# A change to a kernel

A Trainium2 kernel in Tile for eight cores. Each change is traced through the code before it is run; then its result is given, and at the end why.

## The inputs

From the reference program:

~~~python
kernel_name = 'mk_decoder_preln_d1_seqx_r8_5b6403'
~~~

The reference program's inputs, by name, type and shape, before any split over the cores:

~~~text
x: bfloat16 [32, 128, 128]
ctx_1024: bfloat16 [32, 77, 128]
L0_attn_Wq: bfloat16 [128, 128]
L0_attn_bq: bfloat16 [128]
L0_attn_Wk: bfloat16 [128, 128]
L0_attn_bk: bfloat16 [128]
L0_attn_Wv: bfloat16 [128, 128]
L0_attn_bv: bfloat16 [128]
L0_attn_Wp: bfloat16 [128, 128]
L0_attn_bp: bfloat16 [128]
L0_xattn_Wq: bfloat16 [128, 128]
L0_xattn_bq: bfloat16 [128]
L0_xattn_Wk: bfloat16 [128, 128]
L0_xattn_bk: bfloat16 [128]
L0_xattn_Wv: bfloat16 [128, 128]
L0_xattn_bv: bfloat16 [128]
L0_xattn_Wo: bfloat16 [128, 128]
L0_xattn_bo: bfloat16 [128]
L0_ffn_Wg: bfloat16 [128, 8]
L0_ffn_bg: bfloat16 [8]
L0_ffn_W1: bfloat16 [8, 128, 512]
L0_ffn_b1: bfloat16 [8, 512]
L0_ffn_W2: bfloat16 [8, 512, 128]
L0_ffn_b2: bfloat16 [8, 128]
L0_ffn_gamma: bfloat16 [128]
L0_ffn_beta: bfloat16 [128]
~~~

## The kernel

This version passes the check below.

~~~python
import numpy as np
import ml_dtypes
from contextlib import ExitStack
from concourse import bass, mybir
from concourse.libnrt import (
    PhysicalAddress,
    get_dma_mask_from_physical,
    logical_to_physical_core_id,
)
BF = mybir.dt.bfloat16
F32 = mybir.dt.float32
ACT = mybir.ActivationFunctionType
OP = mybir.AluOpType
AX = mybir.AxisListType
ET = mybir.EngineType
SHARD = ("core_a", "core_b", "hbm")
PSUM = bass.MemoryType.PSUM
NK = 77
VW = 56
SC = float(1.0 / np.sqrt(8.0))
def input_shard_spec():
    return {"x": (SHARD, None, None), "ctx_1024": (SHARD, None, None)}
def _consts():
    d = np.arange(128)
    inv = 1.0 / 10000.0 ** (np.arange(0, 8, 2, dtype=np.float32) / 8)
    fr = np.arange(128, dtype=np.float32)[None, :] * inv[(d % 8) // 2][:, None]
    cos = np.cos(fr)
    sin = np.sin(fr) * np.where(d % 2 == 0, -1.0, 1.0)[:, None]
    f32 = np.concatenate([cos, sin], axis=1).astype(np.float32)
    mask = np.zeros((128, 4, 128), np.float32)
    for j in range(4):
        mask[(d % 32) // 8 == j, j, :] = 1.0
    bf = np.concatenate([np.eye(128, dtype=np.float32), mask.reshape(128, 512)], axis=1)
    return f32, bf.astype(ml_dtypes.bfloat16)
def kernel(tc, ins, outs):
    nc = tc.nc
    out = outs[0]
    f32c, bfc = _consts()
    d_f32 = nc.inline_tensor(f32c, name="c_f32")
    d_bf = nc.inline_tensor(bfc, name="c_bf")
    P = lambda s: "L0_" + s
    with ExitStack() as ctx:
        cpool = ctx.enter_context(tc.tile_pool(name="const", bufs=1))
        wk = ctx.enter_context(tc.tile_pool(name="work", bufs=2))
        hp = ctx.enter_context(tc.tile_pool(name="hid", bufs=3))
        ps_s = ctx.enter_context(tc.tile_pool(name="ps_s", bufs=2, space=PSUM))
        ps_m = ctx.enter_context(tc.tile_pool(name="ps_m", bufs=3, space=PSUM))
        ps_w = ctx.enter_context(tc.tile_pool(name="ps_w", bufs=1, space=PSUM))
        ctx.enter_context(tc.manual_schedule())
        def ct(name, shape, dt=BF):
            return cpool.tile(shape, dt, name=name)
        def mps(shape, dt=F32):
            return ps_m.tile(shape, dt, name="mp", tag="mp")
        sp = nc.sync
        xb = ct("xb", [128, 4, 128])
        cb = ct("cb", [128, 640])
        cf = ct("cf", [128, 256], F32)
        ident = cb[:, 0:128]
        mask4 = cb[:, 128:640].rearrange("p (j t) -> p j t", j=4)
        cosT, sinT = cf[:, 0:128], cf[:, 128:256]
        ones = ct("ones", [128, 256])
        nc.vector.memset(ones[:], 1.0)
        nhalf = ct("nhalf", [128, 2], F32)
        nc.vector.memset(nhalf[:], -0.5)
        eps = ct("eps", [128, 1], F32)
        nc.vector.memset(eps[:], 1e-5)
        rows = ct("rows", [128, 10, 128])
        BQ, BK, BQS, BKS, BV, BP, CQ, CK, CV, CO = range(10)
        nc.gpsimd.memset(rows[:], 0.0)
        xv = ins["x"][:, :, :].rearrange("b t d -> t b d")
        sp.dma_start(out=xb[:, 0:2, :], in_=xv[:, 0:2, :])
        sp.dma_start(out=xb[:, 2:4, :], in_=xv[:, 2:4, :])
        sp.dma_start(out=cb[:], in_=d_bf[:, :])
        def loadw(name, key, eng=sp):
            t = ct(name, [128, 128])
            eng.dma_start(out=t[:], in_=ins[P(key)][:, :])
            return t
        def loadrow(i, key, eng=sp):
            eng.dma_start(out=rows[0:1, i, :], in_=ins[P(key)][None, :])
        wq = loadw("wq", "attn_Wq")
        wkk = loadw("wk", "attn_Wk")
        loadrow(BQ, "attn_bq")
        loadrow(BK, "attn_bk")
        sp.dma_start(out=cf[:], in_=d_f32[:, :])
        wv = loadw("wv", "attn_Wv")
        loadrow(BV, "attn_bv")
        cx = ct("cx", [NK, 4, 128])
        sp.dma_start(out=cx[:], in_=ins["ctx_1024"][:, :, :].rearrange("b k d -> k b d"))
        w2r = ct("w2r", [128, 4, 128])
        WK2, WV2, WQ2, WO2 = range(4)
        def loadx(i, key):
            sp.dma_start(out=w2r[:, i, :], in_=ins[P("xattn_" + key)][:, :])
        loadx(WK2, "Wk")
        loadx(WV2, "Wv")
        loadx(WQ2, "Wq")
        loadx(WO2, "Wo")
        loadrow(CK, "xattn_bk")
        loadrow(CV, "xattn_bv")
        wp = loadw("wp", "attn_Wp")
        loadrow(BP, "attn_bp")
        loadrow(CQ, "xattn_bq")
        loadrow(CO, "xattn_bo")
        xp = ct("xp", [128, 2, 2, 128])
        for p in range(2):
            sp.dma_start(
                out=xp[:, p],
                in_=ins["x"][2 * p : 2 * p + 2, :, :].flatten().rearrange("(t i d) -> t i d", i=2, d=128),
            )
        w1 = ct("w1", [128, 8, 512])
        wl = ct("wl", [128, 8, 512])
        wg = ct("wg", [128, 8])
        wgl = ct("wgl", [128, 8])
        w2 = ct("w2", [128, 8, 4, 128])
        b2 = ct("b2", [128, 2, 128])
        gam = ct("gam", [128, 128])
        bet = ct("bet", [128, 128])
        nc.gpsimd.memset(b2[:], 0.0)
        W1 = ins[P("ffn_W1")]
        sp.dma_start(out=wg[0:127, :], in_=ins[P("ffn_Wg")][0:127, :])
        sp.dma_start(out=wg[127:128, :], in_=ins[P("ffn_bg")][None, :])
        sp.dma_start(out=wgl[:], in_=ins[P("ffn_Wg")][127:128, :].to_broadcast([128, 8]))
        sp.dma_start(out=w1[0:127, :, :], in_=W1[:, 0:127, :].rearrange("e d h -> d e h"))
        sp.dma_start(out=w1[127:128, :, :], in_=ins[P("ffn_b1")][:, :].unsqueeze(0))
        sp.dma_start(
            out=wl[:], in_=W1[:, 127:128, :].rearrange("e o h -> o e h").to_broadcast([128, 8, 512])
        )
        sp.dma_start(
            out=w2[:], in_=ins[P("ffn_W2")][:, :, :].rearrange("e (c p) d -> p e c d", p=128)
        )
        for b in range(2):
            sp.dma_start(out=b2[8 * b : 8 * b + 8, b, :], in_=ins[P("ffn_b2")][:, :])
        sp.dma_start(out=gam[:], in_=ins[P("ffn_gamma")][None, :].to_broadcast([128, 128]))
        sp.dma_start(out=bet[:], in_=ins[P("ffn_beta")][None, :].to_broadcast([128, 128]))
        onesp = ct("onesp", [128, VW])
        nc.gpsimd.memset(onesp[:], 0.0)
        nc.gpsimd.memset(onesp[:, 24:32], 1.0)
        va = ct("va", [128, 4, 16, VW])
        vx = ct("vx", [NK, 4, 16, VW])
        for p in range(2):
            nc.vector.memset(va[:, 2 * p : 2 * p + 2], 0.0)
        xhb = [ct(f"xhb{p}", [128, 2, 128]) for p in range(2)]
        cbb = [ct(f"cbb{p}", [128, 128]) for p in range(2)]
        every = [ct(f"every{p}", [128, 8, 2, 128]) for p in range(2)]
        wsw = ct("wsw", [128, 2, 128])
        def swap(copy, dst, src):
            o = dst.rearrange("p (c s) -> p c s", s=2)
            v = src.rearrange("p (c s) -> p c s", s=2)
            copy(out=o[:, :, 0], in_=v[:, :, 1])
            copy(out=o[:, :, 1], in_=v[:, :, 0])
        def ln_moments(srcs, mv=None):
            n = len(srcs)
            st = wk.tile([128, n, 6], F32, name="st", tag=f"st{n}")
            if mv is None:
                mv = wk.tile([128, n, 2], F32, name="mv", tag=f"mv{n}", bufs=4)
            for i, src in enumerate(srcs):
                nc.vector.bn_stats(out=st[:, i, :], in_=src)
            for i in range(n):
                nc.vector.bn_aggr(out=mv[:, i, :], in_=st[:, i, :])
            return mv
        def ln_stats(srcs, into=None):
            n = len(srcs)
            mv = ln_moments(srcs, into and into[0])
            ve = wk.tile([128, n], F32, name="ve", tag=f"ve{n}")
            nc.vector.tensor_scalar(
                out=ve[:].unsqueeze(2), in0=mv[:, :, 1:2], scalar1=1e-5, scalar2=None, op0=OP.add
            )
            rs = into[1] if into else wk.tile([128, n], F32, name="rs", tag=f"rs{n}", bufs=4)
            nc.gpsimd.tensor_tensor(out=rs[:], in0=ve[:], in1=nhalf[:, 0:n], op=OP.pow)
            return mv, rs
        def ln_apply(dst, src, mv, rs, i=0):
            nc.vector.tensor_scalar(
                out=dst,
                in0=src,
                scalar1=mv[:, i, 0:1],
                scalar2=rs[:, i : i + 1],
                op0=OP.subtract,
                op1=OP.mult,
            )
        def turn(shape, dt=F32):
            return ps_w.tile(shape, dt, name="wps", tag="wps")
        wps = turn([128, 512])
        def warm(n, rhs=None):
            rhs = cb[:, 0:512] if rhs is None else rhs
            w = rhs.shape[-1]
            for _ in range(n):
                nc.tensor.matmul(wps[:, 512 - w : 512], ones[:, 0:128], rhs, start=True, stop=True)
        flat = lambda t: t.rearrange("p b t -> p (b t)")
        pself = [[ct(f"ps{b}{h}", [128, 8, 128]) for h in range(2)] for b in range(4)]
        pcross = [[ct(f"pc{b}{h}", [NK, 8, 128]) for h in range(2)] for b in range(4)]
        xhT = [ct(f"xhT{p}", [128, 2, 128]) for p in range(2)]
        comb = [ct(f"comb{p}", [128, 2, 8], F32) for p in range(2)]
        acc = [ct(f"acc{p}", [128, 2, 128], F32) for p in range(2)]
        xbt = [ct(f"xbt{p}", [128, 2, 128], F32) for p in range(2)]
        xh = [ct(f"xh{p}", [128, 2, 128], F32) for p in range(2)]
        q2m = [ct(f"q2m{b}", [128, 4, 128]) for b in range(4)]
        xn = [ct(f"xn{p}", [128, 2, 128]) for p in range(2)]
        xt = [ct(f"xt{p}", [128, 2, 128]) for p in range(2)]
        n2 = [ct(f"n2{b}", [128, 128]) for b in range(4)]
        t2 = [ct(f"t2{b}", [128, 128]) for b in range(4)]
        qk = ct("qk", [128, 2, 512])
        qm = ct("qm", [128, 4, 4, 128])
        def ln1(p):
            src = [xb[:, 2 * p + b, :] for b in range(2)]
            mv = ln_moments(src)
            lv = wk.tile([128, 2], F32, name="lv", tag="lv")
            nc.scalar.activation(out=lv[:].unsqueeze(2), in_=mv[:, :, 1:2], func=ACT.Ln, bias=eps[:])
            rs = wk.tile([128, 2], F32, name="rs", tag="rs2", bufs=4)
            nc.scalar.activation(out=rs[:], in_=lv[:], func=ACT.Exp, scale=-0.5)
            sts1[p] = src, mv, rs
        def ln1_apply(p):
            src, mv, rs = sts1[p]
            for b in range(2):
                ln_apply(xn[p][:, b, :], src[b], mv, rs, b)
        def tr1(p):
            pt = mps([128, 2, 128], BF)
            for b in range(2):
                nc.tensor.transpose(pt[:, b, :], xn[p][:, b, :], ident)
            nc.scalar.copy(out=xt[p][:], in_=pt[:])
        def proj(p):
            if p == 0:
                pq = ps_s.tile([128, 4, 256], F32, name="pq", tag="s")
                qs = [pq[:, i, :] for i in range(4)]
                halves = [pq[:, 0:2, :], pq[:, 2:4, :]]
            else:
                halves = [mps([128, 2, 256]) for _ in range(2)]
                qs = [h[:, i, :] for h in halves for i in range(2)]
            for i, (w, r) in enumerate(
                ((wq[:], BQ), (wkk[:], BK), (wsw[:, 0, :], BQS), (wsw[:, 1, :], BKS))
            ):
                nc.tensor.matmul(qs[i], rows[:, r, :], ones[:], start=True, stop=False)
                nc.tensor.matmul(qs[i], w, flat(xt[p][:]), start=False, stop=True)
            return halves
        def rope(p, pq, bs):
            n = len(bs)
            sl = slice(128 * bs[0], 128 * bs[-1] + 128)
            ta = wk.tile([128, 2, n, 128], BF, name="ta", tag=f"ta{n}")
            tb = wk.tile([128, 2, n, 128], BF, name="tb", tag=f"tb{n}")
            for t, i, cs in ((ta, 0, cosT), (tb, 1, sinT)):
                nc.vector.tensor_tensor(
                    out=t[:],
                    in0=pq[i][:, :, sl].rearrange("p i (b t) -> p i b t", b=n),
                    in1=cs.unsqueeze(1).unsqueeze(1).to_broadcast([128, 2, n, 128]),
                    op=OP.mult,
                )
            nc.vector.tensor_tensor(
                out=qk[:, :, 256 * p + sl.start : 256 * p + sl.stop], in0=ta[:].rearrange("p i b t -> p i (b t)"),
                in1=tb[:].rearrange("p i b t -> p i (b t)"), op=OP.add,
            )
            for b in bs:
                nc.vector.tensor_tensor(
                    out=qm[:, 2 * p + b],
                    in0=qk[:, 0:1, 256 * p + 128 * b : 256 * p + 128 * b + 128].to_broadcast([128, 4, 128]),
                    in1=mask4,
                    op=OP.mult,
                )
        def vself(p):
            pv = mps([128, 2, 128])
            for b in range(2):
                nc.tensor.matmul(pv[:, b, :], ones[:, 0:128], rows[:, BV, :], start=True, stop=False)
                nc.tensor.matmul(pv[:, b, :], xt[p][:, b, :], wv[:], start=False, stop=True)
            for b in range(2):
                nc.scalar.copy(out=va[:, 2 * p + b, :, 24:32], in_=pv[:, b, :].rearrange("p (h d) -> p h d", d=8))
        stile = {}
        def smm(i, hf):
            b = i % 4
            if i < 4:
                n, keys, q = 128, qk[:, 1, 128 * b : 128 * b + 128], qm[:, b]
            else:
                n, keys, q = NK, kx[:, b, :], q2m[b][:]
            s = ps_s.tile([128, 2, 512], F32, name="s", tag="s")
            for gg in range(2):
                g = 2 * hf + gg
                nc.tensor.matmul(
                    s[0:n, gg, :],
                    keys[32 * g : 32 * g + 32, :],
                    q[32 * g : 32 * g + 32, :, :].rearrange("p j t -> p (j t)"),
                    start=True,
                    stop=True,
                )
            stile[i, hf] = (s, n)
        def sexp(i, hf):
            s, n = stile.pop((i, hf))
            nc.scalar.activation(
                out=(pself if i < 4 else pcross)[i % 4][hf][:].rearrange("p h t -> p (h t)"),
                in_=s[0:n].rearrange("p a t -> p (a t)"),
                func=ACT.Exp,
                scale=SC,
            )
        def values(po, n, probs, vals):
            for j in range(4):
                for g in range(4):
                    h = 4 * g + j
                    lo = 24 - 8 * j
                    nc.tensor.matmul(
                        po[32 * g : 32 * g + 32, :],
                        onesp[0:n, lo : lo + 32] if vals is None else vals[:, h, lo : lo + 32],
                        probs[h // 8][:, h % 8, :],
                        start=j == 0,
                        stop=j == 3,
                    )
        ots = ct("ots", [128, 4, 128])
        otc = ct("otc", [128, 4, 128])
        sts = [None] * 8
        sts1 = {}
        po = {}
        def fill(ap, n):
            w = ap.shape[-1]
            for _ in range(n):
                nc.tensor.matmul(ap, ones[:, 0:128], cb[:, 0:w], start=True, stop=True)
        def dens(i):
            if i not in po:
                po[i] = mps([128, 2, 128])
            values(po[i][:, 1], 128 if i < 4 else NK, (pself if i < 4 else pcross)[i % 4], None)
        def vals(i):
            b = i % 4
            pv[i] = po[i][:, 0] if i < 7 else mps([128, 128])[:]
            if i < 4:
                values(pv[i], 128, pself[b], va[:, b])
            else:
                values(pv[i], NK, pcross[b], vx[:, b])
        span = ct("span", [128, 2, 8], F32)
        def norm_ln(i):
            lds[i] = wk.tile([128, 128], F32, name="ld", tag="ld")
            nc.scalar.activation(out=lds[i][:], in_=po[i][:, 1], func=ACT.Ln)
        def norm_exp(i):
            rcs[i] = wk.tile([128, 128], F32, name="rc", tag="rc")
            nc.scalar.activation(out=rcs[i][:], in_=lds.pop(i)[:], func=ACT.Exp, scale=-1.0)
        def norm_mul(i):
            ot = ots if i < 4 else otc
            nc.vector.tensor_tensor(out=ot[:, i % 4, :], in0=pv.pop(i), in1=rcs.pop(i)[:], op=OP.mult)
        def spans(i):
            o = po.pop(i) if i < 7 else po[i]
            for k, op in ((0, OP.max), (1, OP.min)):
                nc.vector.tensor_reduce(out=span[:, k, i : i + 1], in_=o[:, 1], axis=AX.X, op=op)
        def x1(i):
            if i not in xps:
                xps[i] = mps([128, 128])
            x = xps[i]
            nc.tensor.matmul(x[:], ident, xb[:, i, :], start=True, stop=False)
            nc.tensor.matmul(x[:], ones[:, 0:128], rows[:, BP, :], start=False, stop=False)
            nc.tensor.matmul(x[:], ots[:, i, :], wp[:], start=False, stop=True)
            sts[i] = ln_stats([x[:]])
        def x2(p, again=False):
            x = xps[4 + p] = wps[:, 256 * p : 256 * p + 256].rearrange("t (i d) -> t i d", i=2)
            for i in range(2):
                nc.tensor.matmul(x[:, i, :], ident, xp[:, p, i, :], start=True, stop=False)
                for bias in (BP, CO):
                    nc.tensor.matmul(x[:, i, :], ones[:, 0:128], rows[:, bias, :], start=False, stop=False)
                for o, w in ((ots, wp[:]), (otc, w2t[:, WO2, :])):
                    nc.tensor.matmul(
                        x[:, i, :], flat(o[:, 2 * p : 2 * p + 2])[:, i::2], w, start=False, stop=o is otc
                    )
            if p == 0:
                x2_stats(p, again)
        def x2_stats(p, again=False):
            x = xps[4 + p]
            sts[4 + p] = ln_stats([x[:, i, :] for i in range(2)], sts[4 + p] if again else None)
        def tr2(i):
            pts[i] = mps([128, 128], BF)
            nc.tensor.transpose(pts[i][:], n2[i][:], ident)
        def ap3(p):
            for i in range(2):
                ln_apply(xhb[p][:, i, 0:127], xps[4 + p][:, i, 0:127], *sts[4 + p], i)
        def tr3(p):
            pts[4 + p] = mps([128, 2, 128], BF)
            for i in range(2):
                nc.tensor.transpose(pts[4 + p][:, i, :], xhb[p][:, i, :], ident)
        def evac2(i):
            nc.scalar.copy(out=t2[i][:], in_=pts.pop(i)[:])
        def evac3(p):
            (nc.vector.tensor_copy if p == 0 else nc.scalar.copy)(out=xhT[p][:], in_=pts.pop(4 + p)[:])
        def rest(p):
            for i in range(2):
                ln_apply(xh[p][:, i, :], xps[4 + p][:, i, :], *sts[4 + p], i)
        def rest2(p):
            x = xps[4 + p]
            nc.vector.tensor_tensor(
                out=xbt[p][:], in0=x, in1=bet[:].unsqueeze(1).to_broadcast([128, 2, 128]), op=OP.add
            )
        lds = {}
        pv = {}
        rcs = {}
        xps = {}
        pts = {}
        pqs = {}
        def q2(i):
            pqs[i] = mps([128, 1, 128])
            nc.tensor.matmul(pqs[i][:, 0, :], rows[:, CQ, :], ones[:, 0:128], start=True, stop=False)
            nc.tensor.matmul(pqs[i][:, 0, :], w2t[:, WQ2, :], t2[i][:], start=False, stop=True)
        def mask2(i):
            nc.vector.tensor_tensor(
                out=q2m[i][:], in0=pqs.pop(i)[:].to_broadcast([128, 4, 128]), in1=mask4, op=OP.mult
            )
        gts = {}
        def gate_c(p):
            pl = mps([128, 2, 8])
            for b in range(2):
                nc.tensor.matmul(pl[:, b, :], xhT[p][:, b, :], wg[:], start=True, stop=True)
            lg = wk.tile([128, 2, 8], F32, name="lg", tag="lg")
            nc.vector.tensor_copy(out=lg[:], in_=pl[:])
            mx = wk.tile([128, 2, 8], F32, name="mx", tag="mx")
            for b in range(2):
                nc.vector.max(out=mx[:, b, :], in_=lg[:, b, :])
            lc = wk.tile([128, 2, 8], F32, name="lc", tag="lc")
            sel = wk.tile([128, 2, 8], F32, name="sel", tag="sel")
            sm = wk.tile([128, 2, 1], F32, name="sm", tag="sm")
            nc.vector.tensor_tensor(out=sm[:], in0=mx[:, :, 0:1], in1=mx[:, :, 1:2], op=OP.add)
            nc.vector.tensor_tensor(
                out=sel[:], in0=lg[:], in1=mx[:, :, 1:2].to_broadcast([128, 2, 8]), op=OP.is_ge
            )
            nc.vector.scalar_tensor_tensor(
                out=lc[:], in0=sm[:].to_broadcast([128, 2, 8]), scalar=-0.5, in1=lg[:], op0=OP.mult, op1=OP.add
            )
            gts[p] = lc, sel
        def gate_t(p):
            lc, sel = gts.pop(p)
            th = wk.tile([128, 2, 8], F32, name="th", tag="th")
            nc.scalar.activation(out=th[:], in_=lc[:], func=ACT.Tanh)
            nc.vector.scalar_tensor_tensor(
                out=th[:], in0=th[:], scalar=1.0, in1=sel[:], op0=OP.add, op1=OP.mult
            )
            nc.vector.tensor_scalar(out=comb[p][:], in0=th[:], scalar1=0.5, scalar2=None, op0=OP.mult)
            nc.vector.tensor_copy(
                out=cbb[p][:, 0:16], in_=comb[p][:].rearrange("p b e -> p (b e)")
            )
        def gate_b(p):
            pt = mps([128, 128], BF)
            nc.tensor.transpose(pt[:], cbb[p][:], ident)
            cT = wk.tile([128, 128], BF, name="cT", tag="cT")
            nc.vector.tensor_copy(out=cT[:], in_=pt[:])
            gts[p] = cT
        def gate_d(p):
            cT = gts.pop(p)
            pb = mps([128, 2, 128])
            nc.tensor.matmul(flat(pb[:]), cT[:], flat(b2[:]), start=True, stop=True)
            nc.vector.tensor_tensor(out=acc[p][:], in0=pb[:], in1=xh[p][:], op=OP.add)
        hts = {}
        ups = {}
        pys = {}
        def up_mm(p, e):
            if (p, e) not in ups:
                ups[p, e] = ps_s.tile([128, 4, 256], F32, name="hs", tag="s")
            s = ups[p, e]
            for c in range(4):
                nc.tensor.matmul(
                    s[:, c, :], w1[:, e, c * 128 : (c + 1) * 128], flat(xhT[p][:]), start=True, stop=True
                )
        def up_act(p, e):
            s = ups.pop((p, e))
            hts[p, e] = hp.tile([128, 4, 256], BF, name="hT", tag="hT")
            nc.scalar.activation(
                out=hts[p, e][:].rearrange("p c t -> p (c t)"),
                in_=s[:].rearrange("p c t -> p (c t)"),
                func=ACT.Gelu,
            )
        def up(p, e):
            up_mm(p, e)
            up_act(p, e)
        def last():
            hT = hts.pop((1, 7))
            for b in range(2):
                py = mps([128, 128])
                for c in range(4):
                    nc.tensor.matmul(
                        py[:], hT[:, c, 128 * b : 128 * b + 128], w2[:, 7, c, :], start=c == 0, stop=c == 3
                    )
                nc.vector.scalar_tensor_tensor(
                    out=acc[1][:, b, :], in0=py[:], scalar=comb[1][:, b, 7:8], in1=acc[1][:, b, :],
                    op0=OP.mult, op1=OP.add,
                )
            mv = ln_moments([acc[1][:, b, :] for b in range(2)])
            lv = wk.tile([128, 2], F32, name="lv", tag="lv")
            nc.scalar.activation(out=lv[:].unsqueeze(2), in_=mv[:, :, 1:2], func=ACT.Ln, bias=eps[:])
            rs = wk.tile([128, 2], F32, name="rs", tag="rs2", bufs=4)
            nc.scalar.activation(out=rs[:], in_=lv[:], func=ACT.Exp, scale=-0.5)
            scale_add(1, mv, rs)
        def down(p, e):
            hT = hts.pop((p, e))
            py = mps([128, 2, 128])
            for b in range(2):
                for c in range(4):
                    nc.tensor.matmul(
                        py[:, b, :],
                        hT[:, c, 128 * b : 128 * b + 128],
                        w2[:, e, c, :],
                        start=c == 0,
                        stop=c == 3,
                    )
            pys[p, e] = py
        def addto(p, e):
            py = pys.pop((p, e))
            for b in range(2):
                nc.vector.scalar_tensor_tensor(
                    out=acc[p][:, b, :],
                    in0=py[:, b, :],
                    scalar=comb[p][:, b, e : e + 1],
                    in1=acc[p][:, b, :],
                    op0=OP.mult,
                    op1=OP.add,
                )
        mine = [ct(f"mine{p}", [128, 2, 128]) for p in range(2)]
        def finish(p):
            scale_add(p, *ln_stats([acc[p][:, b, :] for b in range(2)]))
        def scale_add(p, mv, rs):
            z = wk.tile([128, 2, 128], F32, name="z", tag="z")
            for b in range(2):
                nc.vector.scalar_tensor_tensor(
                    out=z[:, b, :], in0=acc[p][:, b, :], scalar=mv[:, b, 0:1], in1=gam[:],
                    op0=OP.subtract, op1=OP.mult,
                )
            for b in range(2):
                nc.vector.scalar_tensor_tensor(
                    out=mine[p][:, b, :], in0=z[:, b, :], scalar=rs[:, b : b + 1], in1=xbt[p][:, b, :],
                    op0=OP.mult, op1=OP.add,
                )
        def send(p, cc):
            ev = every[p][:]
            for arm in tc.SwitchCoreId([ET.Pool]):
                rank = arm.logical % 8
                node = arm.node_id_4
                base = arm.logical - rank
                phys = [logical_to_physical_core_id(base + r, node, trn_type="TRN2") for r in range(8)]
                if rank == 0:
                    n = sum(bin(get_dma_mask_from_physical(phys[r], phys[0])).count("1") for r in range(1, 8))
                    if p == 0:
                        cc.wait_entry_barrier(synchronizes=[every[0][:], every[1][:]])
                    nc.gpsimd.tensor_copy(out=ev[:, 0], in_=mine[p][:])
                    cc.wait_inc(cc.sems[p], n, acquire=[ev])
                else:
                    pa = PhysicalAddress.from_phys(phys[0], node_id=node)
                    cc.remote_dma(
                        ev[:, rank],
                        mine[p][:],
                        remote_sem=cc.sems[p],
                        pid=pa.pnc,
                        routing_id=pa.rid,
                        dma_engine_mask=get_dma_mask_from_physical(phys[rank], phys[0]),
                    )
        def store(p):
            ov = out[:, :, :].flatten().rearrange("(r q t k) -> q t r k", r=8, q=2, t=128)
            nc.sync.dma_start(out=ov[p], in_=every[p][:].rearrange("t r i d -> t r (i d)"))
        def w1sub(e):
            nc.gpsimd.tensor_tensor(out=w1[0:127, e], in0=w1[0:127, e], in1=wl[0:127, e], op=OP.subtract)
        LIM = 1e17
        within = ct("within", [128, 2, 8])
        flag = ct("flag", [1, 1], mybir.dt.int32)
        def guard_cmp():
            for k, lim, op in ((0, LIM, OP.is_le), (1, 1.0 / LIM, OP.is_ge)):
                nc.vector.tensor_scalar(
                    out=within[:, k], in0=span[:, k], scalar1=lim, scalar2=None, op0=op
                )
        def guard_flag():
            pf = mps([1, 16])
            nc.tensor.matmul(
                pf[:], ones[:, 0:1], within[:].rearrange("p a b -> p (a b)"), start=True, stop=True
            )
            least = wk.tile([1, 1], F32, name="least", tag="least")
            nc.vector.tensor_reduce(out=least[:], in_=pf[:], axis=AX.X, op=OP.min)
            nc.vector.tensor_scalar(out=flag[:], in0=least[:], scalar1=127.5, scalar2=None, op0=OP.is_lt)
        gq = ct("gq", [128, 128])
        gkm = ct("gkm", [128, 4, 128])
        gv = ct("gv", [128, 16, VW])
        gx = ct("gx", [128, 128])
        gd = ct("gd", [128, 2, 4, 128], F32)
        gp = ct("gp", [128, 2, 4, 128])
        def safe_attention(n, q, k, v, probs, o):
            nc.vector.tensor_copy(out=gv[0:n], in_=v)
            nc.vector.tensor_tensor(
                out=gkm[:, :, 0:n], in0=k.to_broadcast([128, 4, n]), in1=mask4[:, :, 0:n], op=OP.mult
            )
            for hf in range(2):
                s = ups[0, hf][:].rearrange("p (a c) t -> p a (c t)", a=2)
                for gg in range(2):
                    g = 2 * hf + gg
                    nc.tensor.matmul(
                        s[:, gg, 0 : 4 * n],
                        q[32 * g : 32 * g + 32, :],
                        gkm[32 * g : 32 * g + 32, :, 0:n],
                        start=True,
                        stop=True,
                    )
                sv = s[:, :, 0 : 4 * n].rearrange("p a (j t) -> p a j t", j=4)
                mx = wk.tile([128, 2, 4, 1], F32, name="gm", tag="gm")
                nc.vector.tensor_reduce(out=mx[:, :, :, 0], in_=sv, axis=AX.X, op=OP.max)
                nc.vector.tensor_tensor(
                    out=gd[:, :, :, 0:n], in0=sv, in1=mx[:].to_broadcast([128, 2, 4, n]), op=OP.subtract
                )
                nc.scalar.activation(out=gd[:, :, :, 0:n], in_=gd[:, :, :, 0:n], func=ACT.Exp, scale=SC)
                den = wk.tile([128, 2, 4, 1], F32, name="gn", tag="gn")
                nc.vector.tensor_reduce(out=den[:, :, :, 0], in_=gd[:, :, :, 0:n], axis=AX.X, op=OP.add)
                nc.vector.reciprocal(out=den[:], in_=den[:])
                nc.vector.tensor_tensor(
                    out=gp[:, :, :, 0:n], in0=gd[:, :, :, 0:n], in1=den[:].to_broadcast([128, 2, 4, n]), op=OP.mult
                )
                pt = mps([128, 8, 128], BF)
                for h in range(8):
                    nc.tensor.transpose(pt[0:n, h, :], gp[:, h // 4, h % 4, 0:n], ident)
                nc.scalar.copy(out=probs[hf][:], in_=pt[0:n])
            po = mps([128, 1, 128])
            values(po[:, 0], n, probs, gv[0:n])
            nc.vector.tensor_copy(out=o, in_=po[:])
        def safe_batch(b):
            at = bass.ds(b * 128, 128)
            one = bass.ds(b, 1)
            nc.vector.tensor_copy(out=gq[:], in_=qk[:, 0, at])
            nc.vector.tensor_copy(out=gx[:], in_=xb[:, one, :])
            safe_attention(128, gq[:], qk[:, 1:2, at], va[:, one], pself[0], ots[:, one, :])
            nc.vector.tensor_copy(out=gq[:], in_=ots[:, one, :])
            x = mps([128, 128])
            nc.tensor.matmul(x[:], ident, gx[:], start=True, stop=False)
            nc.tensor.matmul(x[:], ones[:, 0:128], rows[:, BP, :], start=False, stop=False)
            nc.tensor.matmul(x[:], gq[:], wp[:], start=False, stop=True)
            ln_apply(n2[0][:], x[:], *ln_stats([x[:]]))
            tr2(0)
            evac2(0)
            q2(0)
            nc.vector.tensor_copy(out=gq[:], in_=pqs.pop(0)[:, 0, :])
            safe_attention(NK, gq[:], kx[:, one, :], vx[:, one], pcross[0], otc[:, one, :])
        nc.scalar.preload_act_table_set("natural_log_exp_and_others")
        warm(18, ones[:])
        ln1(0)
        ln1(1)
        ln1_apply(0)
        swap(nc.scalar.copy, wsw[:, 0, :], wq[:])
        swap(nc.scalar.copy, wsw[:, 1, :], wkk[:])
        swap(nc.gpsimd.tensor_copy, rows[:, BQS, :], rows[:, BQ, :])
        swap(nc.gpsimd.tensor_copy, rows[:, BKS, :], rows[:, BK, :])
        tr1(0)
        ln1_apply(1)
        warm(1)
        pq0 = proj(0)
        nc.gpsimd.memset(vx[:], 0.0)
        for p in range(2):
            nc.gpsimd.memset(xhb[p][:, :, 127:128], 1.0)
            nc.gpsimd.memset(cbb[p][:], 0.0)
        rope(0, pq0, [0])
        tr1(1)
        vself(0)
        pq1 = proj(1)
        rope(0, pq0, [1])
        smm(0, 0)
        sexp(0, 0)
        rope(1, pq1, [0, 1])
        warm(2)
        smm(0, 1)
        sexp(0, 1)
        vself(1)
        smm(1, 0)
        w2t = ct("w2t", [128, 4, 128])
        cxt = ct("cxt", [128, 4, NK])
        kx = ct("kx", [128, 4, NK])
        def ctx_w():
            pt = turn([128, 4, 128], BF)
            for i in range(4):
                nc.tensor.transpose(pt[:, i, :], w2r[:, i, :], ident)
            nc.vector.tensor_copy(out=w2t[:], in_=pt[:])
        def ctx_t():
            pt = turn([128, 4, 80], BF)
            for b in range(4):
                nc.tensor.transpose(pt[:, b, 0:NK], cx[:, b, :], ident[0:NK, 0:NK])
            nc.vector.tensor_copy(out=cxt[:], in_=pt[:, :, 0:NK])
        def ctx_k():
            pk = turn([128, 4, NK])
            nc.tensor.matmul(
                pk[:], rows[:, CK, :], ones[:, 0:NK].unsqueeze(1).to_broadcast([128, 4, NK]), start=True, stop=False
            )
            nc.tensor.matmul(pk[:], w2t[:, WK2, :], cxt[:], start=False, stop=True)
            nc.vector.tensor_copy(out=kx[:], in_=pk[:])
        def ctx_v(bs):
            n = len(bs)
            pv = turn([NK, n, 128])
            for k, b in enumerate(bs):
                nc.tensor.matmul(pv[:, k, :], ones[:, 0:NK], rows[:, CV, :], start=True, stop=False)
                nc.tensor.matmul(pv[:, k, :], cxt[:, b, :], w2t[:, WV2, :], start=False, stop=True)
            nc.vector.tensor_copy(
                out=vx[:, bs[0] : bs[-1] + 1, :, 24:32], in_=pv[:].rearrange("p b (h d) -> p b h d", d=8)
            )
        ctx_w()
        for i in range(1, 9):
            dens(i - 1)
            if i < 7:
                vals(i - 1)
            if 3 <= i <= 6:
                q2(i - 3)
                mask2(i - 3)
            if 2 <= i <= 5:
                ln_apply(n2[i - 2][:], xps[i - 2][:], *sts[i - 2])
            if i < 8:
                smm(i, 1)
                sexp(i, 0)
            if i == 1:
                xps[0] = mps([128, 128])
                fill(xps[0][:], 5)
            norm_ln(i - 1)
            norm_exp(i - 1)
            if i == 8:
                ups[0, 0] = ps_s.tile([128, 4, 256], F32, name="hs", tag="s")
                vals(7)
                break
            if i == 7:
                vals(6)
            norm_mul(i - 1)
            if i == 7:
                ap3(0)
            spans(i - 1)
            sexp(i, 1)
            if i < 7:
                if i > 2:
                    wps = turn([128, 512])
                    warm(1)
                smm(i + 1, 0)
            if i == 6:
                x2(0)
            if 2 <= i <= 5:
                tr2(i - 2)
                evac2(i - 2)
            if i <= 4:
                x1(i - 1)
            if i == 7:
                po[7] = mps([128, 2, 128])
                fill(flat(po[7][:]), 2)
            if i == 1:
                ctx_t()
            if i == 2:
                ctx_k()
            if i in (3, 4):
                ctx_v([2 * i - 6, 2 * i - 5])
            if i == 5:
                warm(2)
            if i == 2:
                nc.gpsimd.tensor_tensor(out=wg[0:127], in0=wg[0:127], in1=wgl[0:127], op=OP.subtract)
            for e in {3: (0,), 4: (1,), 5: (2, 3), 6: (), 7: (4, 5)}.get(i, ()):
                w1sub(e)
        fill(ups[0, 0][:].rearrange("p c t -> p (c t)")[:, 0:512], 1)
        tr3(0)
        evac3(0)
        fill(ups[0, 0][:].rearrange("p c t -> p (c t)")[:, 0:512], 1)
        nc.scalar.preload_act_table_set("gelu_and_others")
        spans(7)
        guard_cmp()
        up_mm(0, 0)
        guard_flag()
        norm_mul(7)
        up_mm(0, 1)
        unsafe = nc.values_load(flag[0:1, 0:1], min_val=0, max_val=1)
        with tc.If(unsafe != 0):
            nc.scalar.preload_act_table_set("natural_log_exp_and_others")
            with tc.For_i(0, 4, 1) as b:
                safe_batch(b)
            x2(0, True)
            ap3(0)
            tr3(0)
            evac3(0)
            up_mm(0, 0)
            up_mm(0, 1)
            nc.scalar.preload_act_table_set("gelu_and_others")
        gate_c(0)
        x2(1)
        up_act(0, 0)
        rest(0)
        gate_t(0)
        up_act(0, 1)
        x2_stats(1)
        for e in range(6, 8):
            w1sub(e)
        up(0, 2)
        gate_b(0)
        rest2(0)
        down(0, 0)
        gate_d(0)
        up(0, 3)
        addto(0, 0)
        down(0, 1)
        addto(0, 1)
        ap3(1)
        rest(1)
        rest2(1)
        up(0, 4)
        for p in range(2):
            nc.gpsimd.memset(every[p][:], 0.0)
        down(0, 2)
        addto(0, 2)
        seq = [(0, e) for e in range(8)] + [(1, e) for e in range(8)]
        with tc.collective(
            replica_groups=[list(range(8))], shared_outs=[every[0][:], every[1][:]], sems=2
        ) as cc:
            for i in range(3, 15):
                if i + 2 < 16:
                    up(*seq[i + 2])
                if i == 7:
                    gate_b(1)
                down(*seq[i])
                addto(*seq[i])
                if i == 3:
                    tr3(1)
                    evac3(1)
                if i == 4:
                    gate_c(1)
                if i == 5:
                    gate_t(1)
                if i == 7:
                    gate_d(1)
                if i == 7:
                    finish(0)
                if i == 8:
                    send(0, cc)
                    store(0)
            nc.scalar.preload_act_table_set("natural_log_exp_and_others")
            last()
            send(1, cc)
        store(1)
~~~

## The check

Each version is built for the chip and then run in the instruction-level simulator with its race detector on. The run must end, and the outputs must be finite and agree with the reference within bounds. A version can fail by a data race, a semaphore race, a deadlock, NaN or inf, wrong values, a read of memory that it has not written, or a refusal by the build. The simulator fills memory that was never written with NaN and refuses most reads of bytes that still belong to an earlier tile. Tile gives a tile its slot at its first write; tiles of one tag take their slots in the order in which the code first writes them, while other ready work may be reordered; a deadlock over slots is found when the kernel is built. The race detector takes semaphore waits and drains, with what follows from them, as order. Queue order serves between TensorE's matmuls and transposes, except in the row-tile case below; on another engine it does not order a compute instruction's write after an earlier compute instruction's read, whatever the distance. It also counts as data races, when nothing orders them, two engines on one PSUM bank and 32-partition quadrant, reads included; two matmuls from different row tiles of one tiling mode into one bank and quadrant; and two Pool instructions in which different Q7 cores both read or both write the same 16 partitions, the cores being counted from each operand's start partition. A wait on an engine's compute instruction covers its earlier compute instructions. Most reads of SBUF or PSUM bytes last written under another tensor's name are refused, padding included.

## Change 1, to the kernel above

~~~diff
--- before.py
+++ after.py
@@ -433,7 +433,7 @@
             cT = gts.pop(p)
             pb = mps([128, 2, 128])
             nc.tensor.matmul(flat(pb[:]), cT[:], flat(b2[:]), start=True, stop=True)
-            nc.vector.tensor_tensor(out=acc[p][:], in0=pb[:], in1=xh[p][:], op=OP.add)
+            nc.vector.tensor_tensor(out=acc[p][:], in0=pb[:], in1=acc[p][:], op=OP.add)
         hts = {}
         ups = {}
         pys = {}
@@ -494,7 +494,7 @@
                     out=acc[p][:, b, :],
                     in0=py[:, b, :],
                     scalar=comb[p][:, b, e : e + 1],
-                    in1=acc[p][:, b, :],
+                    in1=(xh if e == 0 else acc)[p][:, b, :],
                     op0=OP.mult,
                     op1=OP.add,
                 )
@@ -731,16 +731,17 @@
                 nc.gpsimd.tensor_tensor(out=wg[0:127], in0=wg[0:127], in1=wgl[0:127], op=OP.subtract)
             for e in {3: (0,), 4: (1,), 5: (2, 3), 6: (), 7: (4, 5)}.get(i, ()):
                 w1sub(e)
-        fill(ups[0, 0][:].rearrange("p c t -> p (c t)")[:, 0:512], 1)
+        spare = ups[0, 0][:].rearrange("p c t -> p (c t)")[:, 0:512]
+        fill(spare, 1)
+        spans(7)
+        guard_cmp()
         tr3(0)
         evac3(0)
-        fill(ups[0, 0][:].rearrange("p c t -> p (c t)")[:, 0:512], 1)
         nc.scalar.preload_act_table_set("gelu_and_others")
-        spans(7)
-        guard_cmp()
+        fill(spare, 1)
+        norm_mul(7)
+        guard_flag()
         up_mm(0, 0)
-        guard_flag()
-        norm_mul(7)
         up_mm(0, 1)
         unsafe = nc.values_load(flag[0:1, 0:1], min_val=0, max_val=1)
         with tc.If(unsafe != 0):
@@ -758,26 +759,26 @@
         x2(1)
         up_act(0, 0)
         rest(0)
+        up_act(0, 1)
         gate_t(0)
-        up_act(0, 1)
+        up(0, 2)
+        down(0, 0)
+        addto(0, 0)
         x2_stats(1)
         for e in range(6, 8):
             w1sub(e)
-        up(0, 2)
+        up(0, 3)
+        down(0, 1)
         gate_b(0)
+        addto(0, 1)
         rest2(0)
-        down(0, 0)
-        gate_d(0)
-        up(0, 3)
-        addto(0, 0)
-        down(0, 1)
-        addto(0, 1)
         ap3(1)
         rest(1)
         rest2(1)
         up(0, 4)
         for p in range(2):
             nc.gpsimd.memset(every[p][:], 0.0)
+        gate_d(0)
         down(0, 2)
         addto(0, 2)
         seq = [(0, e) for e in range(8)] + [(1, e) for e in range(8)]
@@ -799,10 +800,9 @@
                 if i == 5:
                     gate_t(1)
                 if i == 7:
-                    gate_d(1)
-                if i == 7:
                     finish(0)
                 if i == 8:
+                    gate_d(1)
                     send(0, cc)
                     store(0)
             nc.scalar.preload_act_table_set("natural_log_exp_and_others")
~~~

### Trace

1. Hunks in order.
 - `gate_d`: `in1` becomes `acc[p]` instead of `xh[p]`; `acc` is updated in place with `pb` (tag mp).
 - `addto`: expert 0 takes `in1` from `xh[p]`, the others from `acc[p]`.
 - Pre-If block: `spare` names the 512-column slice of `ups[0, 0]`; `spans(7)`/`guard_cmp` go before `tr3(0)`, `norm_mul(7)` before `guard_flag`, and `guard_flag` before `up_mm(0, 0)`. Tags mp (3 slots) and s (2 slots).
 - After the If: `gate_t(0)` after `up_act(0, 1)`; `down(0, 0)`/`addto(0, 0)` early; `x2_stats(1)`, `gate_b(0)`, `rest2(0)` later; `gate_d(0)` after the `every` memsets. Tags mp, s, hT (3 slots), cT.
 - Loop: `gate_d(1)` moves from i=7 to i=8, after `addto(1, 0)`.

2. Who writes `acc[0]` first? `addto(0, 0)` now writes both halves b=0,1 as py·comb + `xh`, covering [128,2,128]. `addto(0, 1)` reads that, then `gate_d(0)` adds `pb`, then `addto(0, 2)`. The bias term lands once, before `finish(0)` at i=7. The sum is the same apart from fp32 ordering.

3. Are `comb[0]` and `xh[0]` ready at `addto(0, 0)`? The order is `rest(0)`, `up_act(0, 1)`, `gate_t(0)`, `up(0, 2)`, `down(0, 0)`, `addto(0, 0)`. `rest` writes both halves of `xh[0]`, and `gate_t` writes all of `comb[0]`. Both precede the read under their own names, and Tile adds the waits.

4. For p=1: `seq[8]` is (1,0). At i=8 `addto(*seq[8])` writes `acc[1]` from `xh[1]`, which `rest(1)` filled before the collective; `comb[1]` comes from `gate_t(1)` at i=5. Then `gate_d(1)` adds in place, and i=9 continues with (1,1). Does anything touch `acc[1]` before i=8? `finish(0)` reads `acc[0]` only. The last trip, i=14, handles (1,6), and `last()` adds (1,7) to `acc[1]`.

5. `gts` bookkeeping: `gate_c(0)` sets (lc, sel), `gate_t(0)` pops it, `gate_b(0)` sets cT, `gate_d(0)` pops it; for p=1 the stages are i=4, 5, 7, 8. No KeyError, and one cT at a time is live in two slots. `cbb[0]` is written by `gate_t(0)` ahead of the transpose in `gate_b(0)`.

6. mp slots before the If: `po[7]`, `pv[7]`, then `pts[4]` from `tr3(0)` make three. `po[6]`, also backing `pv[6]`, had its last readers `norm_mul(6)` and `spans(6)` at i=7, so the third slot is free. `pf` is a fourth tile: by then `spans(7)` and `norm_ln(7)` have read `po[7]`, `evac3(0)` has read `pts[4]`, and `norm_mul(7)` has read `pv[7]`. All releases precede it in code.

7. Could the queues form a cycle there? TensorE: fill, transposes, fill, `pf`, `up_mm`. VectorE: spans, compares, `evac3`, `norm_mul`, then the reduce of `pf`. `pf` waits on `within`, issued before `evac3`; `evac3` waits only on transposes ahead of `pf`; `norm_mul` waits on ScalarE's `norm_exp(7)`, issued earlier. Every edge points backwards.

8. `spare`: both fills still precede `up_mm(0, 0)`, which rewrites all four 256-column parts with `start=True`. The fill data never reach Gelu. In the If, `ups[0, 0]` and `ups[0, 1]` both exist already, as `safe_attention` needs. `otc` batch 3 is written by `norm_mul(7)` before the If and `x2(1)`.

9. hT slots: (0,0), (0,1), (0,2) are live; `down(0, 0)` frees one before `up(0, 3)`, and `down(0, 1)` another before `up(0, 4)`. s slots: `up(0, 2)` reuses what `up_act(0, 0)` released, and `up(0, 3)` what `up_act(0, 1)` released. mp: `py(0,1)` is held across `gate_b(0)`'s `pt`, two of three.

10. `x2_stats(1)` comes later, yet precedes `ap3(1)` and `rest(1)`, its readers; `wps` has no new turn between. Its pow and `w1sub(6)`, `w1sub(7)` on Pool still precede `up(0, 6)` at i=4.

11. Operand legality: `gate_d` has one PSUM and one SBUF input; `addto` likewise plus an SBUF pointer scalar, all starting at partition 0. The Trainium skill's PSUM page allows VectorE one PSUM tensor input, which holds. In-place patterns are identical, so no shifted overlap. PSUM banks stay with separate live tiles, guarded by Tile.

12. Nothing found fails. The riskiest access is the first read in `addto(0, 0)`, closed by `(xh if e == 0 else acc)` with `rest(0)` and `gate_t(0)` ahead of it. The forecast is a pass.

Verdict before the run: it passes the check (chance of passing: 94 in 100).

### Result

The version passed the check.

## Why change 1 passed

A near version read memory that it had not written, or went out of bounds:

~~~text
concourse.bass_interp.WorkerFailure: Worker process crashed during simulation: 1 (exit code 1), 2 (exit code 1), 3 (exit code 1), 4 (exit code 1), 5 (exit code 1), 6 (exit code 1), 7 (exit code 1), 8 (exit code 1)
Worker 1 raised RuntimeError: Attempt to read data for sbuf tensor acc1_211 (id: 59) accessed memory that's uninitialized
(The other workers' errors are in this exception's `raised`, and on stderr.)
~~~

From that version to this one:

~~~diff
--- before.py
+++ after.py
@@ -801,8 +801,7 @@
                     gate_t(1)
                 if i == 7:
-                    gate_d(1)
-                if i == 7:
                     finish(0)
                 if i == 8:
+                    gate_d(1)
                     send(0, cc)
                     store(0)
~~~

The change makes expert 0's `addto` the first writer of `acc[p]`, through `in1=(xh if e == 0 else acc)[p][:, b, :]`. `gate_d`, which used to be that writer with `in1=xh[p][:]`, now reads `acc[p][:]` as an operand. So `gate_d(p)` must come after `addto(p, 0)` in code order.

The place most easily broken is p=1. `seq[8]` is (1, 0), so `addto(1, 0)` runs at i=8. In the near version `gate_d(1)` still stood under `if i == 7`, where `addto(*seq[7])` is (0, 7): nothing had written `acc[1]`. Its message, "sbuf tensor acc1_211 ... uninitialized", names that buffer, and moving the call under `if i == 8` is the only difference between the two versions. In this version `addto(*seq[i])` stands above that branch, so both 128-column halves of `acc[1]` are written from `xh[1]` before `gate_d(1)` reads them.

The deciding rule, that a read of never-written SBUF by a VectorE operand such as `acc[1]` in `gate_d(1)` is refused, comes from the check and the message. For p=0, `addto(0, 0)` and `addto(0, 1)` both precede the moved `gate_d(0)`. The sum keeps the same terms, only in another order.

On a chip. No chip run of this version is shown, and a pass in the simulator leaves that open.

The trace in hindsight. The forecast was right. Step 4 decided it: it places `addto(1, 0)` at i=8 before `gate_d(1)` and finds no earlier touch of `acc[1]`; step 2 does the same for p=0. The closing step names `addto(0, 0)` as the riskiest read, though the near failure was the read of `acc[1]` in `gate_d(1)`, which step 4 had closed. The result settles that the reordered mp, s and hT slots build without deadlock.

To carry over. When an accumulator's initial value moves from one helper to another, find the first write of each instance by running the loop to its index, and check that the helper that now reads it comes later for every instance.
